# Startup loads of the layer weights and of the broadcast bias and parameter rows: their semaphores and the waits on them

A Trainium2 kernel in raw Bass, reviewed for correctness before it was run.

## The reference

~~~python
import numpy as np
import jax
import jax.numpy as jnp
def _softmax(x, axis=-1):
    return jax.nn.softmax(x, axis=axis)
def _gelu(x):
    return jax.nn.gelu(x, approximate=True)
def _silu(x):
    return jax.nn.silu(x)
def _sigmoid(x):
    return jax.nn.sigmoid(x)
def _layernorm(x, axis=-1, eps=1e-05):
    m = jnp.mean(x, axis=axis, keepdims=True)
    v = jnp.var(x, axis=axis, keepdims=True)
    return (x - m) / jnp.sqrt(v + eps)
def _scatter_add(tgt, idx, src, axis=0):
    return tgt.at[idx].add(src)
def _segment_sum(src, seg, n):
    return jax.ops.segment_sum(src, seg, n)
kernel_name = 'mk_adj_resnorm_d2_adj_r2_8384bf'
def setup_inputs(seed: int=0):
    np.random.seed(seed)
    _w = jnp.asarray
    def _rec_inputs():
        import jax
        import jax.numpy as jnp
        _gk = jax.random.key(seed)
        x = -0.0005207 + 1.001 * jax.random.normal(jax.random.fold_in(_gk, 1), (8, 2048, 64), jnp.float32)
        _w = (1.0 + jnp.arange(2048, dtype=jnp.float32)) ** (-0.5)
        _w = _w / _w.mean()
        _pij = jnp.clip(0.00390625 * _w[:, None] * _w[None, :], 0.0, 1.0)
        _a = jax.random.uniform(jax.random.fold_in(_gk, 2), (2048, 2048)) < _pij
        adj = _a.astype(jnp.int32)
        return (x, adj)
    x, adj = _rec_inputs()
    def _L0_gnn_setup():
        import jax, jax.numpy as jnp
        import numpy as np
        B, N, FIN, FOUT = (8, 2048, 64, 64)
        NEG_SLOPE = 0.01
        key = jax.random.key(seed)
        k1, k2, k3, k4, k5 = jax.random.split(key, 5)
        inp = jax.random.normal(k1, (B, N, FIN), dtype=jnp.float32)
        adj = jax.random.randint(k2, (N, N), 0, 2, dtype=jnp.int32)
        W_w = jax.random.normal(k3, (FOUT, FIN), dtype=jnp.float32) * (1.0 / np.sqrt(FIN))
        W_b = jax.random.normal(k4, (FOUT,), dtype=jnp.float32) * 0.01
        a = jax.random.normal(k5, (2 * FOUT, N), dtype=jnp.float32) * (1.414 / np.sqrt(2 * FOUT + N))
        return {'inp': inp, 'adj': adj, 'W_w': W_w, 'W_b': W_b, 'a': a}
    _L0_gnn_all = _L0_gnn_setup()
    _L0_gnn_in = {k: v for k, v in _L0_gnn_all.items() if k in ('W_w', 'W_b', 'a')}
    del _L0_gnn_all
    def _L1_gnn_setup():
        import jax, jax.numpy as jnp
        import numpy as np
        NEG = -1e+16
        LN_EPS = 1e-05
        def _gat_layer(h, mask, b):
            scores = jnp.einsum('...nd,...md->...nm', h, h)
            scores = jnp.where(mask, scores, NEG)
            attn = jax.nn.softmax(scores, axis=-1)
            return jnp.einsum('...nm,...md->...nd', attn, h) + b
        key = jax.random.key(seed)
        ks = jax.random.split(key, 6)
        B, N, C, H, D = (8, 1024, 64, 4, 64)
        x = jax.random.normal(ks[0], (B, N, C), dtype=jnp.float32)
        graph = jax.random.randint(ks[1], (N, N), 0, 2, dtype=jnp.int32)
        bnd_h = float(np.sqrt(6.0 / (C + D)))
        Wh = jax.random.uniform(ks[2], (H, D, C), jnp.float32, -bnd_h, bnd_h)
        bh = jnp.zeros((H, D), jnp.float32)
        bnd_o = float(np.sqrt(6.0 / (H * D + D)))
        Wo = jax.random.uniform(ks[3], (D, H * D), jnp.float32, -bnd_o, bnd_o)
        bo = jnp.zeros((D,), jnp.float32)
        gamma = jnp.ones((D,), jnp.float32)
        beta = jnp.zeros((D,), jnp.float32)
        return {'x': x, 'graph': graph, 'Wh': Wh, 'bh': bh, 'Wo': Wo, 'bo': bo, 'gamma': gamma, 'beta': beta}
    _L1_gnn_all = _L1_gnn_setup()
    _L1_gnn_in = {k: v for k, v in _L1_gnn_all.items() if k in ('Wh', 'bh', 'Wo', 'bo', 'gamma', 'beta')}
    del _L1_gnn_all
    return {'x': x, 'adj': adj, 'L0_gnn_W_w': _L0_gnn_in['W_w'], 'L0_gnn_W_b': _L0_gnn_in['W_b'], 'L0_gnn_a': _L0_gnn_in['a'], 'L1_gnn_Wh': _L1_gnn_in['Wh'], 'L1_gnn_bh': _L1_gnn_in['bh'], 'L1_gnn_Wo': _L1_gnn_in['Wo'], 'L1_gnn_bo': _L1_gnn_in['bo'], 'L1_gnn_gamma': _L1_gnn_in['gamma'], 'L1_gnn_beta': _L1_gnn_in['beta']}
def reference(x, adj, L0_gnn_W_w, L0_gnn_W_b, L0_gnn_a, L1_gnn_Wh, L1_gnn_bh, L1_gnn_Wo, L1_gnn_bo, L1_gnn_gamma, L1_gnn_beta):
    import jax
    import jax.numpy as jnp
    def _L0_gnn_ref(inp, adj, W_w, W_b, a):
        import jax, jax.numpy as jnp
        import numpy as np
        B, N, FIN, FOUT = (8, 2048, 64, 64)
        NEG_SLOPE = 0.01
        h = jnp.einsum('bnf,of->bno', inp, W_w) + W_b
        h = h.at[:, 0, :].set(0.0)
        mask = (adj[1:, :] > 0).astype(h.dtype)
        neigh = jnp.einsum('ji,bjf->bif', mask, h[:, :N - 1, :])
        s = jnp.einsum('bif,fi->bi', h, a[:FOUT]) + jnp.einsum('bif,fi->bi', neigh, a[FOUT:])
        s = s.at[:, 0].set(0.0)
        hsum = h.sum(axis=1)
        h_prime = s[:, :, None] * hsum[:, None, :]
        return jnp.where(h_prime >= 0, h_prime, NEG_SLOPE * h_prime)
    def _L1_gnn_ref(x, graph, Wh, bh, Wo, bo, gamma, beta):
        import jax, jax.numpy as jnp
        import numpy as np
        NEG = -1e+16
        LN_EPS = 1e-05
        def _gat_layer(h, mask, b):
            scores = jnp.einsum('...nd,...md->...nm', h, h)
            scores = jnp.where(mask, scores, NEG)
            attn = jax.nn.softmax(scores, axis=-1)
            return jnp.einsum('...nm,...md->...nd', attn, h) + b
        B, N, C = x.shape
        H, D, _ = Wh.shape
        mask = graph + jnp.eye(N, dtype=graph.dtype) > 0
        h = jnp.einsum('bnc,hdc->bhnd', x, Wh)
        out_h = _gat_layer(h, mask[None, None], bh[None, :, None, :])
        cat = jnp.transpose(out_h, (0, 2, 1, 3)).reshape(B, N, H * D)
        z = jax.nn.leaky_relu(cat, negative_slope=0.2)
        h2 = jnp.einsum('bnk,dk->bnd', z, Wo)
        out2 = _gat_layer(h2, mask[None], bo)
        z2 = jax.nn.leaky_relu(out2, negative_slope=0.2)
        mu = jnp.mean(z2, axis=-1, keepdims=True)
        var = jnp.mean(jnp.square(z2 - mu), axis=-1, keepdims=True)
        out = (z2 - mu) * jax.lax.rsqrt(var + LN_EPS) * gamma + beta
        return out
    x = _layernorm(x + _L0_gnn_ref(x, adj, L0_gnn_W_w, L0_gnn_W_b, L0_gnn_a), axis=-1)
    x = _layernorm(x + _L1_gnn_ref(x, adj, L1_gnn_Wh, L1_gnn_bh, L1_gnn_Wo, L1_gnn_bo, L1_gnn_gamma, L1_gnn_beta), axis=-1)
    return x
_drawn_inputs = setup_inputs
def setup_inputs(seed=0):
    import zlib
    import numpy as np
    out = dict(_drawn_inputs(seed))
    spreads = {'L1_gnn_bh': (0.0, 0.1),
     'L1_gnn_bo': (0.0, 0.1),
     'L1_gnn_gamma': (1.0, 0.2),
     'L1_gnn_beta': (0.0, 0.1)}
    factors = {}
    for name, (base, spread) in spreads.items():
        noise = np.random.default_rng([zlib.crc32(name.encode()), seed]).standard_normal(out[name].shape)
        drawn = base * np.exp(spread * noise) if base else spread * noise
        out[name] = jnp.asarray(drawn.astype(out[name].dtype))
    for name, factor in factors.items():
        out[name] = (out[name] * factor).astype(out[name].dtype)
    return out
~~~

## The kernel before

This version failed with a semaphore race:

~~~text
SemaphoreRace: PE (I-4742) waits for semaphore $105 weights_loaded >= 32, which can be met by SP (I-61) (incremented it to 16), SP (I-62) (incremented it to 32) and also by SP (I-68) (incremented it to 96), SP (I-69) (incremented it to 112): on hardware the wait may pass after either.
~~~

Parts that the change does not touch are left out, as marked.

~~~python
from contextlib import ExitStack, contextmanager
import concourse.bass as bass
from concourse import mybir
ALU = mybir.AluOpType
ACT = mybir.ActivationFunctionType
AX = mybir.AxisListType
F32 = mybir.dt.float32
F16 = mybir.dt.float16
BF16 = mybir.dt.bfloat16
I32 = mybir.dt.int32
U32 = mybir.dt.uint32
P = 128
B, N, D = 8, 2048, 64
H = 4
NT = N // P
BD = B * D
BANK = 512
SCALE = 32768.0
MASKED_SCORE = 1e16
EPS = 1e-5
LAYER1 = B * H
INSTANCES = LAYER1 + B
OPERAND_DMAS = 4
G = 4
UNITS = B * NT // G
FLUSH = 8
NORM_FLUSH = 9
LOG_SCALE = 10.397207708399179
HALF = NT // 2 * D
def build(nc, x, adj, w0, b0, a, wh, bh, wo, bo, gamma, beta, out):
    ctx = ExitStack()
    with ctx:
        def sb(name, shape, dt):
            return ctx.enter_context(nc.sbuf_tensor(name, shape, dt))
        def dram(name, shape, dt):
            return nc.dram_tensor(name, shape, dt, kind="Internal").ap()
        made = {}
        def sem(name):
            if name not in made:
                made[name] = ctx.enter_context(nc.semaphore(name))
# ... lines 41 to 54 left out
        bh_rows = sb("bh_rows", [P, H, D], F32)
        rows = sb("rows", [P, 4, D], F32)
        hsum = sb("hsum", [P, BD], F32)
        s1 = sb("s1", [P, NT, B], F32)
# ... lines 59 to 99 left out
        ps = ctx.enter_context(nc.psum_tensor("ps", [P, 8, BANK], F32))
# ... lines 101 to 141 left out
            return buffer[:, u, at // 2:(at + n) // 2].bitcast(F16)
        def x_parts(u):
            return stage16(scores, u, 0, G * P).rearrange("p (s k c) -> p s k c", s=G, k=2)
        def xT_parts(u):
            return stage16(scores, u, G * P, G * P)
        def z_parts(w):
            return stage16(scores, w // 2, w % 2 * H * G * P, H * G * P)
        def z_halves(held, k, part):
            return outs[:, held, :].bitcast(F16).rearrange("p (t k d) -> p t k d", k=2, d=D)[:, 4 * k:4 * k + 4, part, :]
        def group_tmp(k):
            return scratch[:, k % 2 * 4 * D:(k % 2 + 1) * 4 * D]
        def zT_parts(u):
            return stage16(probs, u, 0, H * G * P)
        def h2_parts(w):
            return probsT_hi[:, w % 2, w // 2 * 2, :]
        def h2_part(w, part):
            return h2_parts(w).rearrange("p (s k d) -> p s k d", s=G, k=2)[:, :, part, :]
        def h2T_parts(w):
            return probsT_hi[:, w % 2, w // 2 * 2 + 1, :]
        def quads(eng, step):
            for w in range(4):
                step(w, w, 0)
            with nc.Fori(1, B - 1, engines=(eng.engine,), hint_back_edge=True) as b:
                for w in range(4):
                    step(b * 4 + w, w, b)
            for w in range(4):
                step((B - 1) * 4 + w, w, B - 1)
        def h_parts(w):
            return stage16(probs, w // 2, w % 2 * H * G * P, H * G * P)
        def hT_parts(w):
            return probsT[:, w // 2, w % 2].rearrange("p k n -> p (k n)")
        def banks16(bank, n):
            return ps[:, bank:bank + n, :].rearrange("p a n -> p (a n)").bitcast(F16)
        def within(k):
            return not isinstance(k, int) or 0 <= k < UNITS
        def centred(i):
            return a_work[i % 2][:, 2, :] if i // 2 % 2 == 0 else work2[:, i % 2, :]
        def adj_tile(k):
            return (k + 1) % NT
        def adjacent(t, i):
            return mask[:, t * N + i * P:t * N + (i + 1) * P]
        def high_bank(half):
            return ps[:, 4 + half, :].bitcast(BF16)
        def turns(g, u):
            return (g - u) * 8 + 16
        def out_slot(tt):
            return ps[:, 6 + tt // 4 % 2, tt % 4 * D:(tt % 4 + 1) * D]
        def products(u):
            return ps[:, 2 + 2 * u:4 + 2 * u, :].rearrange("p a n -> p (a n)").rearrange("p (s h d) -> p s h d", s=G, h=H)
        def by_tiles(parts, part):
            return parts.rearrange("p (h s k d) -> p s h k d", h=H, s=G, k=2)[:, :, :, part, :]
        def stores(k, w):
            return (k - w) * 4
        def pairs(k, u):
            return (k - u) * 8
        def by_tile(ap):
            return ap.rearrange("p (t c) -> p t c", c=D)
        def over_features(ap):
            return ap.rearrange("p (t o) -> p t o", o=1).to_broadcast([P, NT, D])
        def parameter(k):
            return rows[:, k:k + 1, :].to_broadcast([P, NT, D])
        def x1_of(b):
            return col(xs, b, NT * D)
        def y_of(b):
            return (hi_lo[:, 0].bitcast(F32), lo_hi[:, 0].bitcast(F32), v_parts[:, 0].bitcast(F32), operands[:, 2, 1].bitcast(F32),
                    hi_lo[:, 1].bitcast(F32), lo_hi[:, 1].bitcast(F32), outs[:, 0], outs[:, 1])[b]
        def sum_of(b):
            return ps[:, 2 * b:2 * b + 2, :].rearrange("p a n -> p (a n)") if b < 4 else x1_of(b)
        def ln_of(k, b):
            return ln[:, k, b * NT:(b + 1) * NT]
        def squares(b):
            return scores[:, 0, b % 2 * NT * D:(b % 2 + 1) * NT * D]
        def group_at(back, lag, second):
            if back(lag) and back(lag)[2] % 4 == 3:
                old, held, tt = back(lag)
                return old, held, tt // 4, (old - (LAYER1 if second else 0)) * 4 + tt // 4 + 1
            return None
        def group_bank(k):
            return ps[:, 6 + k % 2, 0:4 * D]
        def group_out(held, k):
            return outs[:, held, k * 4 * D:(k + 1) * 4 * D]
        def group_squares(k):
            return operands[:, 2, 0, k % 2 * 8 * D:(k % 2 + 1) * 8 * D].bitcast(F32)
        def over_four(ap):
            return ap.rearrange("p (t o) -> p t o", o=1).to_broadcast([P, 4, D])
        def once(eng, made, n):
            eng.wait_ge(sem(f"n_{made}"), n)
        @block.sync
        def _(sp):
            sp.dma_start(w_nat[0:D, 0:D], w0).then_inc(sem("w0_loaded"), 16)
            sp.wait_ge(sem("twice_cleared"), 1)
            for k in range(2):
                sp.dma_start(w0_twice[k * D:(k + 1) * D, k * D:(k + 1) * D], w0).then_inc(sem("w0_loaded"), 16)
                sp.dma_start(w0_twice[k * D:(k + 1) * D, P + k:P + k + 1], b0.rearrange("(c o) -> c o", o=1)).then_inc(sem("w0_loaded"), 16)
            sp.dma_start(a_in, a).then_inc(sem("a_loaded"), 16)
            def load_x(q):
                w = slice(q * G * D, (q + 1) * G * D)
                sp.dma_start(xs[:, :].rearrange("p (b n) -> p b n", b=B)[:, :, w],
                             x.rearrange("b (p t) c -> p b (t c)", t=NT)[:, :, w]).then_inc(sem(f"x_loaded{q}"), 16)
            def load_adj(k):
                t = adj_tile(k)
                sp.dma_start(adj_slots[k % 3], adj.rearrange("(p t) m -> p (t m)", t=NT)[:, t * N:(t + 1) * N]).then_inc(sem(f"adj_loaded{k % 3}"), 16)
            load_x(0)
            load_adj(0)
            sp.dma_start(w_nat[:, D:3 * D].rearrange("p (k c) -> p k c", k=2),
                         wh.rearrange("(k h) d c -> (h d) k c", k=2)).then_inc(sem("weights_loaded"), 16)
            sp.dma_start(w_nat[0:D, 3 * D:7 * D], wo).then_inc(sem("weights_loaded"), 16)
            load_x(1)
            load_adj(1)
            sp.dma_start(bh_rows[:, :, :].rearrange("p h d -> p (h d)"),
                         bh.rearrange("h d -> (h d)").rearrange("(o n) -> o n", o=1).to_broadcast([P, H * D])).then_inc(sem("weights_loaded"), 16)
            for k, row in enumerate((b0, bo, gamma, beta)):
                sp.dma_start(rows[:, k, :], row.rearrange("(o c) -> o c", o=1).to_broadcast([P, D])).then_inc(sem("weights_loaded"), 16)
            load_x(2)
            load_adj(2)
            load_x(3)
            for k in range(3, NT):
                sp.wait_ge(sem("mask_made"), k - 2)
                load_adj(k)
                if k == 12:
                    sp.wait_ge(sem("lo_made"), NT)
                    sp.wait_ge(sem("shift_cleared"), 1)
                    sp.wait_ge(sem("hi_made"), NT)
                    for lo, hi in ((0, 112), (112, 127)):
                        sp.dma_start(shifted[lo + 1:hi + 1, 0:BD], h_hi[lo:hi, (NT - 1) * BD:NT * BD]).then_inc(sem("shifted_in"), 16)
                        sp.dma_start(shifted[lo + 1:hi + 1, BD:2 * BD], h_lo[lo:hi, (NT - 1) * BD:NT * BD]).then_inc(sem("shifted_in"), 16)
            def store_h(b, w):
                sp.wait_ge(sem("p1_lo"), b * 4 + w + 1)
                sp.dma_start(h_d[:, b * H:(b + 1) * H, w * G * P:(w + 1) * G * P] if isinstance(b, int) else
                             h_d[:, bass.ts(b, H), w * G * P:(w + 1) * G * P],
                             h_parts(w).rearrange("p (h n) -> p h n", h=H)).then_inc(sem(f"h_stored{w}"), 16)
            def store_hT(b, w):
                sp.wait_ge(sem("p1_hT_a"), b * 4 + w + 1)
                sp.wait_ge(sem("p1_hT_b"), b * 4 + w + 1)
                sp.dma_start((hT_d[b * H * P:(b + 1) * H * P, w * G * P:(w + 1) * G * P] if isinstance(b, int) else
                              hT_d[bass.ts(b, H * P), w * G * P:(w + 1) * G * P]).rearrange("(h q) n -> q h n", h=H),
                             hT_parts(w).rearrange("p (h n) -> p h n", h=H)).then_inc(sem(f"hT_stored{w}"), 16)
            def serve_units(b):
                for w in range(4):
                    store_h(b, w)
                    store_hT(b, w)
            with sp.Fori(0, B - 1) as b:
                serve_units(b)
            def load_part(i, parity, k):
                s = sem(f"operands{parity}")
                if k == 3:
                    sp.dma_start(v_parts[:, parity, :], h_d[:, i, :] if isinstance(i, int) else h_d[:, bass.ds(i, 1), :]).then_inc(s, 16)
                    return
                to, row, at, rows_ = ((hi_lo, 0, 0, P), (lo_hi, 0, D, D), (lo_hi, D, 0, D))[k]
                at = i * P + at
                sp.dma_start(to[row:row + rows_, parity, :],
                             hT_d[at:at + rows_, :] if isinstance(i, int) else hT_d[bass.ds(at, rows_), :]).then_inc(s, 16)
            for w in range(4):
                sp.wait_ge(sem(f"h_stored{w}"), 4 * (UNITS - 4))
                sp.wait_ge(sem(f"hT_stored{w}"), 4 * (UNITS - 4))
            for k in range(OPERAND_DMAS):
                load_part(0, 0, k)
            serve_units(B - 1)
            for k in range(OPERAND_DMAS):
                load_part(1, 1, k)
            for w in range(4):
                sp.wait_ge(sem(f"h_stored{w}"), 4 * UNITS)
                sp.wait_ge(sem(f"hT_stored{w}"), 4 * UNITS)
            def store_z(i, p, base=0):
                sp.wait_ge(sem("out_copied"), i * 4 + 4)
                gate(sp, "sp")
                sp.dma_start(z_d[:, i - base, :] if isinstance(i, int) else z_d[:, bass.ds(i - base, 1), :], outs[:, p, :]).then_inc(sem(f"z_stored{p}"), 16)
            def tile_step(g, i, t, p, back, second):
                u = t % 2
                for half in range(2):
                    if back(2):
                        sp.wait_ge(sem(f"low{half}"), g - 1)
                        gate(sp, "sp")
                        if half == 0:
                            since(sp, sem("weighed"), g - 3)
                            gate(sp, "sp")
                        w = slice(half * N // 2, (half + 1) * N // 2)
                        sp.dma_start_transpose(lowT[:, u, w].rearrange("p (c q) -> p c q", q=P), low[:, u, w]).then_inc(sem(f"low_turned{half}{u}"), 16)
                k = t - 3
                if 0 <= k < OPERAND_DMAS and not (isinstance(i, int) and i in (0, LAYER1 - 1, LAYER1, INSTANCES - 1)):
                    if k == 0:
                        sp.wait_ge(sem("high_weighed"), i * NT)
                        gate(sp, "sp")
                        sp.wait_ge(sem("weighed"), i * NT)
                        gate(sp, "sp")
                    load_part(i + 1, 1 - p, k)
                if t == 10 and not (isinstance(i, int) and i in (0, LAYER1, INSTANCES - 1)):
                    store_z(i - 1, 1 - p, LAYER1 if second else 0)
                if t == 14 and second and isinstance(i, int) and i == INSTANCES - 1:
                    sp.wait_ge(sem("weighed"), i * NT)
                    sp.wait_ge(sem("high_weighed"), i * NT)
                    for b in range(4):
                        load_y(b)
            def load_y(b):
                sp.wait_ge(sem(f"z_stored{b % 2}"), 8 * (LAYER1 + b - b % 2) + 16)
                sp.dma_start(y_of(b), z_d[:, b, :]).then_inc(sem(f"y_loaded{b}"), 16)
            def load_z(b, w):
                sp.dma_start(z_parts(w).bitcast(F32).rearrange("p (h n) -> p h n", h=H),
                             z_d[:, b * H:(b + 1) * H, w * G * D:(w + 1) * G * D] if isinstance(b, int) else
                             z_d[:, bass.ts(b, H), w * G * D:(w + 1) * G * D]).then_inc(sem(f"z_in{w}"), 16)
            def store_h2(b, w):
                sp.wait_ge(sem("p2_lo"), b * 4 + w + 1)
                gate(sp, "sp")
                sp.dma_start(h_d[:, LAYER1 + b, w * G * P:(w + 1) * G * P] if isinstance(b, int) else
                             h_d[:, bass.ds(b + LAYER1, 1), w * G * P:(w + 1) * G * P],
                             h2_parts(w)).then_inc(sem(f"h2_stored{w}"), 16)
            def store_h2T(b, w):
                sp.wait_ge(sem("p2_hT"), b * 4 + w + 1)
                gate(sp, "sp")
                sp.dma_start(hT_d[(LAYER1 + b) * P:(LAYER1 + b + 1) * P, w * G * P:(w + 1) * G * P] if isinstance(b, int) else
                             hT_d[bass.ts(b + LAYER1, P), w * G * P:(w + 1) * G * P],
                             h2T_parts(w)).then_inc(sem(f"h2T_stored{w}"), 16)
            def p2_step(k, w, b):
                if within(k + 4):
                    sp.wait_ge(sem("p2_zT"), k + 1)
                    gate(sp, "sp")
                    load_z(b + 1, w)
                if within(k - 3):
                    store_h2T(b if w == 3 else b - 1, (w + 1) % 4)
                if within(k - 2):
                    store_h2(b if w >= 2 else b - 1, (w + 2) % 4)
            unrolled(sp, tile_step, 0, LAYER1)
            for b in range(4):
# ... lines 365 to 398 left out
        def _(pool):
# ... lines 400 to 428 left out
            pool.tensor_copy(bias.rearrange("p (b h) d -> p b (h d)", h=H),
                             bh_rows[:, :, :].rearrange("p (o h) d -> p o (h d)", o=1).to_broadcast([P, B, H * D])).then_inc(sem("bias_made"), 1)
            def mask_step(t):
                m = col(mask, t, N)
# ... lines 433 to 464 left out
        def _(pe):
# ... lines 466 to 475 left out
            turned.then_inc(sem("a_turned"), 1)
            pe.wait_ge(sem("weights_loaded"), 16 * 2)
            for k in range(2):
                pe.transpose(ps[0:D, 0, D + k * P:D + (k + 1) * P], w_nat[:, D + k * D:D + (k + 1) * D], ident[:, :])
# ... lines 480 to 697 left out
                    old, held, tt = back(1)
                    if isinstance(i, int) and i == 0 and t <= 2:
                        act.wait_ge(sem(f"h_stored{2 * t - 2}"), 4 * UNITS)
                        act.wait_ge(sem(f"h_stored{2 * t - 1}"), 4 * UNITS)
                    act.wait_ge(sem("max_shifted"), g)
                    since(act, sem("turned1"), g - 2)
                    since(act, sem("low1"), g - 2)
                    act.activation(probs[:, 1 - u, :], scores[:, 1 - u, :], ACT.Exp, bias=shifted_max[:, 1 - u:2 - u], scale=-1.0,
                                   accum_out=row_sum[:, held, tt:tt + 1]).then_inc(sem("exp_done"), 1)
                if group_at(back, 5, second) and not second:
                    old, held, k, n = group_at(back, 5, second)
                    act.wait_ge(sem("out_biased"), n)
                    act.activation(group_bank(k), group_tmp(k), ACT.Copy, scale=0.2).then_inc(sem("out_fifth"), 1)
                if group_at(back, 6, second) and not second:
                    old, held, k, n = group_at(back, 6, second)
                    act.wait_ge(sem("out_leaky"), n)
                    if k == 0:
                        since(act, sem(f"z_stored{held}"), (old - held) * 8)
                    act.copy(z_halves(held, k, 0), by_tile(group_bank(k))).then_inc(sem("out_high"), 1)
                if second and group_at(back, 5, second):
                    old, held, k, n = group_at(back, 5, second)
                    act.wait_ge(sem("n_biased"), n)
                    act.activation(group_bank(k), group_out(held, k), ACT.Copy, scale=0.2).then_inc(sem("n_fifth"), 1)
                if second and group_at(back, 7, second):
                    old, held, k, n = group_at(back, 7, second)
                    act.wait_ge(sem("n_centred"), n)
                    act.square(group_squares(k), group_bank(k)).then_inc(sem("n_squared"), 1)
                if back(2):
                    if isinstance(i, int) and i == 0 and t <= 3:
                        act.wait_ge(sem(f"hT_stored{t - 2}"), 4 * UNITS)
                    if second and isinstance(i, int) and i == LAYER1 and t < 4:
                        act.wait_ge(sem(f"h2_stored{2 + u}"), 4 * UNITS)
                        act.wait_ge(sem(f"h2T_stored{2 + u}"), 4 * UNITS)
                    since(act, sem("high_weighed"), g - 3)
                    act.wait_ge(sem("turned1"), g - 1)
                    act.copy(highT[:, u, N // 2:N], high_bank(1)).then_inc(sem("high_copied1"), 1)
            unrolled(act, tile_step, 0, LAYER1)
            def copy_zT(k, u):
                act.wait_ge(sem("p2_zT"), k + 1)
                since(act, sem("p2_h"), k - 1)
                act.copy(zT_parts(u)[:, 0:2 * G * P], banks16(2 * u, 1)).then_inc(sem("p2_zT_a"), 1)
            def p2_step(k, w, b):
                u = w % 2
                if within(k + 1):
                    copy_zT(k + 1, 1 - u)
                act.wait_ge(sem("p2_h"), k + 1)
                since(act, sem("p2_turned"), k - 1)
                since(act, sem(f"h2_stored{w}"), (k - w) * 4)
                act.copy(h2_part(w, 0), ps[:, 4 + u, 0:G * D].rearrange("p (s d) -> p s d", s=G)).then_inc(sem("p2_hi"), 1)
            copy_zT(0, 0)
            quads(act, p2_step)
            unrolled(act, tile_step, LAYER1, B)
            def square_x(b):
                once(act, "centred2", b + 1)
                if b >= 2:
                    once(act, "ssq2", b - 1)
                act.square(squares(b), sum_of(b)).then_inc(sem("n_squared2"), 1)
            def scale_x(b):
                once(act, "root2", b // 4 + 1)
                for t in range(NT):
                    w = slice(t * D, (t + 1) * D)
                    scaled = act.activation(x1_of(b)[:, w], sum_of(b)[:, w], ACT.Copy, scale=ln_of(5, b)[:, t:t + 1])
                scaled.then_inc(sem(f"n_done{b}"), 1)
            for b in range(5):
                square_x(b)
            scale_x(0)
            square_x(5)
            scale_x(1)
            square_x(6)
            scale_x(2)
            square_x(7)
            scale_x(3)
            scale_x(6)
        @block.vector
        def _(dve):
            def low_x(k):
                dve.wait_ge(sem(f"x_loaded{k // 4}"), 16)
                dve.wait_ge(sem("hi_made"), k + 1)
                dve.scalar_tensor_tensor(pair(col(h_lo, k, BD)), x_btc[:, :, k, :], node_on[:, k:k + 1], pair(col(h_hi, k, BD)),
                                         ALU.mult, ALU.subtract).then_inc(sem("lo_made"), 1)
            def make_mask(k):
                dve.wait_ge(sem(f"adj_loaded{k % 3}"), k // 3 * 16 + 16)
                dve.tensor_scalar(col(mask, adj_tile(k), N).rearrange("p (t q) -> p t q", t=NT),
                                  adj_slots[k % 3].rearrange("p (q t) -> p t q", t=NT), 0.0, None, ALU.is_gt).then_inc(sem("mask_made"), 1)
            dve.wait_ge(sem("pool_const"), 7)
            low_x(0)
            make_mask(0)
            dve.wait_ge(sem("weights_turned"), 1)
            dve.memset(ps[:, 7, 0:NT + 4], 0.0).then_inc(sem("degree_cleared"), 1)
            dve.wait_ge(sem("w0T2_cleared"), 1)
            for k in range(2):
                dve.tensor_copy(w0T2[k * D:(k + 1) * D, k * D:(k + 1) * D], ps[0:D, 0, 0:D]).then_inc(sem("weights_copied"), 1)
            for k, wT in enumerate((ps[0:D, 0, D:D + H * D], ps[0:D, 1, 0:H * D])):
                for half in range(2):
                    w = slice(half * D, (half + 1) * D)
                    dve.tensor_copy(w16[w, k, 0, :], wT).then_inc(sem("w16_hi"), 1)
                dve.wait_ge(sem("w16_hi"), 2 * k + 2)
                for half in range(2):
                    w = slice(half * D, (half + 1) * D)
                    dve.tensor_tensor(w16[w, k, 1, :], wT, w16[0:D, k, 0, :], ALU.subtract).then_inc(sem("w16_lo"), 1)
            b0_all = rows[:, 0:1, :].to_broadcast([P, B, D])
            dve.wait_ge(sem("a_copied"), 4)
            for k in range(NT):
                if k:
                    low_x(k)
                    make_mask(k)
                v = work[:, k % 2, :]
                dve.tensor_tensor(pair(v), x_btc[:, :, k, :], aT[:, k:k + 1, 0:D].to_broadcast([P, B, D]), ALU.mult).then_inc(sem("s1_prod"), 1)
                dve.wait_ge(sem("s1_prod"), k + 1)
                dve.tensor_reduce(s1[:, k, :], pair(v), AX.X, ALU.add).then_inc(sem("s1_made"), 1)
            dve.wait_ge(sem("weights_loaded"), 16 * 7)
            dve.wait_ge(sem("degree_ready"), 1)
            dve.wait_ge(sem("c_copied"), 1)
            dve.tensor_copy(x_sums, ps[:, 7, NT:NT + 4].rearrange("p (g o) -> p g o", o=1).to_broadcast([P, 4, P])).then_inc(sem("x_sums_made"), 1)
            dve.tensor_tensor(shares[:, :], ps[:, 7, 0:NT], c12[:, :, 1], ALU.mult).then_inc(sem("share_product"), 1)
            dve.wait_ge(sem("share_product"), 1)
            dve.tensor_tensor(shares[:, :], shares[:, :], c12[:, :, 0], ALU.add).then_inc(sem("shares_made"), 1)
            dve.wait_ge(sem("shares_made"), 1)
            dve.wait_ge(sem("s1_made"), NT)
            dve.tensor_tensor(s1[:, :, :], s1[:, :, :], shares[:, :].rearrange("p (t o) -> p t o", o=1).to_broadcast([P, NT, B]),
                              ALU.add).then_inc(sem("s1_made"), 1)
            def over(ap):
                return ap.rearrange("p (b o) -> p b o", o=1).to_broadcast([P, B, D])
            def spread(i):
                v, sm = i % 2, small[:, :, i % 2 * B:(i % 2 + 1) * B]
                dve.wait_ge(sem("a_squared"), i + 1)
                dve.tensor_reduce(sm[:, 2, :], pair(a_work[v][:, 3, :]), AX.X, ALU.add).then_inc(sem("a_ssq"), 1)
            def variance(i):
                sm = small[:, :, i % 2 * B:(i % 2 + 1) * B]
                dve.wait_ge(sem("a_ssq"), i + 1)
                dve.tensor_scalar(sm[:, 2, :], sm[:, 2, :], 1.0 / D, EPS, ALU.mult, ALU.add).then_inc(sem("a_var"), 1)
            for i0 in range(0, NT, 2):
                dve.wait_ge(sem("neigh_ready"), 1 if i0 < 3 else max(2, i0 - 3))
                both = [(i, a_work[i % 2], small[:, :, i % 2 * B:(i % 2 + 1) * B]) for i in (i0, i0 + 1)]
                for i, w, sm in both:
                    dve.tensor_tensor(pair(w[:, 0, :]), pair(ps[:, i % 8, :]), aT[:, i:i + 1, D:P].to_broadcast([P, B, D]),
                                      ALU.mult).then_inc(sem("neigh_free"), 1)
                if i0 == 0:
                    dve.wait_ge(sem("hsum_ready"), 1)
                    dve.scalar_tensor_tensor(pair(hsum[:, :]), b0_all, float(N - 1), pair(ps[:, 7, :]),
                                             ALU.mult, ALU.add).then_inc(sem("hsum_copied"), 1)
                    dve.wait_ge(sem("s1_made"), NT + 1)
                    dve.wait_ge(sem("hsum_copied"), 1)
                for i, w, sm in both:
                    dve.wait_ge(sem("neigh_free"), i + 1)
                    dve.tensor_reduce(sm[:, 0, :], pair(w[:, 0, :]), AX.X, ALU.add).then_inc(sem("s2_made"), 1)
                for i, w, sm in both:
                    dve.wait_ge(sem("s2_made"), i + 1)
                    dve.tensor_tensor(sm[:, 1, :], sm[:, 0, :], s1[:, i, :], ALU.add).then_inc(sem("s_sum"), 1)
                for i, w, sm in both:
                    dve.wait_ge(sem("s_sum"), i + 1)
                    dve.tensor_scalar(sm[:, 1, :], sm[:, 1, :], node_on[:, i:i + 1], None, ALU.mult).then_inc(sem("s_made"), 1)
                for i, w, sm in both:
                    dve.wait_ge(sem("s_made"), i + 1)
                    dve.tensor_tensor(pair(w[:, 0, :]), pair(hsum[:, :]), over(sm[:, 1, :]), ALU.mult).then_inc(sem("hp"), 1)
                if i0:
                    for i in (i0 - 2, i0 - 1):
                        spread(i)
                    for i in (i0 - 2, i0 - 1):
                        variance(i)
                for i, w, sm in both:
                    dve.wait_ge(sem("hp"), i + 1)
                    dve.scalar_tensor_tensor(w[:, 1, :], w[:, 0, :], 0.01, w[:, 0, :], ALU.mult, ALU.max).then_inc(sem("hp_leaky"), 1)
                for i, w, sm in both:
                    dve.wait_ge(sem("hp_leaky"), i + 1)
                    dve.tensor_tensor(pair(w[:, 1, :]), pair(w[:, 1, :]), x_btc[:, :, i, :], ALU.add).then_inc(sem("a_y"), 1)
                for i, w, sm in both:
                    dve.wait_ge(sem("a_y"), i + 1)
                    dve.tensor_reduce(sm[:, 0, :], pair(w[:, 1, :]), AX.X, ALU.add).then_inc(sem("a_mean"), 1)
                for i, w, sm in both:
                    dve.wait_ge(sem("a_mean"), i + 1)
                    since(dve, sem("x1_done"), i - 3)
                    dve.scalar_tensor_tensor(pair(centred(i)), over(sm[:, 0, :]), -1.0 / D, pair(w[:, 1, :]),
                                             ALU.mult, ALU.add).then_inc(sem("a_centred"), 1)
            for i in (NT - 2, NT - 1):
                spread(i)
            for i in (NT - 2, NT - 1):
                variance(i)
            def copy_hT(k, w):
                dve.wait_ge(sem("p1_hT"), k + 1)
                since(dve, sem(f"hT_stored{w}"), stores(k, w))
                dve.tensor_copy(hT_parts(w)[:, 2 * G * P:4 * G * P], banks16(7, 1)).then_inc(sem("p1_hT_b"), 1)
            def p1_step(k, w, b):
                u = w % 2
                dve.wait_ge(sem("p1_hi"), k + 1)
                dve.tensor_tensor(by_tiles(h_parts(w), 1), products(u), by_tiles(h_parts(w), 0), ALU.subtract).then_inc(sem("p1_lo"), 1)
                if within(k - 1):
                    copy_hT(k - 1, (w + 3) % 4)
            quads(dve, p1_step)
            copy_hT(UNITS - 1, 3)
            def tile_step(g, i, t, p, back, second):
                u = t % 2
                for c in range(2):
                    if t < NT:
                        dve.wait_ge(sem(f"scores{c}"), g + 1)
                        if c == 0:
                            since(dve, sem("exp_done"), g - 1)
                        else:
                            dve.wait_ge(sem("masked0"), g + 1)
                        gate(dve, "dve")
                        w = slice(c * 2 * BANK, (c + 1) * 2 * BANK)
                        start = 3.0e38 if c == 0 else neg_max0[:, u:u + 1]
                        dve.tensor_tensor_reduce(scores[:, u, w], ps[:, 2 * c:2 * c + 2, :].rearrange("p a n -> p (a n)"),
                                                 mask[:, t * N + c * 2 * BANK:t * N + (c + 1) * 2 * BANK], -1.0, start, ALU.add, ALU.min,
                                                 (neg_max0 if c == 0 else neg_max)[:, u:u + 1]).then_inc(sem(f"masked{c}"), 1)
                if t < NT:
                    dve.wait_ge(sem("masked1"), g + 1)
                    dve.tensor_scalar(shifted_max[:, u:u + 1], neg_max[:, u:u + 1], LOG_SCALE, None, ALU.add).then_inc(sem("max_shifted"), 1)
                if back(2):
                    if isinstance(i, int) and i == 0 and t <= 3:
                        dve.wait_ge(sem(f"hT_stored{t - 2}"), 4 * UNITS)
                    dve.wait_ge(sem("turned0"), g - 1)
                    since(dve, sem("high_weighed"), g - 3)
                    if second and isinstance(i, int) and i == LAYER1 and t < 4:
                        dve.wait_ge(sem(f"h2_stored{u}"), 4 * UNITS)
                        dve.wait_ge(sem(f"h2T_stored{u}"), 4 * UNITS)
                    dve.tensor_copy(highT[:, u, 0:N // 2], high_bank(0)).then_inc(sem("high_copied0"), 1)
                    old, held, tt = back(2)
                    if tt % 4 == 3:
                        dve.wait_ge(sem("exp_done"), g - 1)
                        dve.reciprocal(row_inv[:, held, tt - 3:tt + 1], row_sum[:, held, tt - 3:tt + 1]).then_inc(sem("inverse"), 1)
                if back(4) and back(4)[2] % 4 == 3:
# ... lines 920 to 927 left out
                    for tt in range(4 * k, 4 * k + 4):
                        added = dve.scalar_tensor_tensor(outs[:, held, tt * D:(tt + 1) * D] if second else group_tmp(k)[:, tt % 4 * D:(tt % 4 + 1) * D], out_slot(tt), row_inv[:, held, tt:tt + 1],
                                                         rows[:, 1, :] if second else bias[:, old, :] if isinstance(old, int) else bias[:, bass.ds(old, 1), :].rearrange("p o d -> p (o d)"),
                                                         ALU.mult, ALU.add)
                    added.then_inc(sem("n_biased" if second else "out_biased"), 1)
# ... lines 933 to 945 left out
            def normalize(back, second):
# ... lines 947 to 957 left out
                if group_at(back, 7, second):
                    old, held, k, n = group_at(back, 7, second)
                    dve.wait_ge(sem("n_squared"), n)
                    dve.tensor_tensor(by_tile(group_out(held, k)), by_tile(group_bank(k)),
                                      rows[:, 2:3, :].to_broadcast([P, 4, D]), ALU.mult).then_inc(sem("out_copied"), 1)
                if group_at(back, 9, second):
                    old, held, k, n = group_at(back, 9, second)
# ... lines 965 to 1042 left out
_INS = ['x', 'adj', 'L0_gnn_W_w', 'L0_gnn_W_b', 'L0_gnn_a', 'L1_gnn_Wh', 'L1_gnn_bh', 'L1_gnn_Wo', 'L1_gnn_bo',
        'L1_gnn_gamma', 'L1_gnn_beta']
def kernel(**inputs):
# ... lines 1046 to 1051 left out
    for name in _INS:
        v = _np.ascontiguousarray(inputs[name])
        arrays[f"in_{name}"] = v
        args.append(nc.dram_tensor(f"in_{name}", v.shape, _mybir.dt.from_np(v.dtype), kind="ExternalInput").ap())
    args.append(nc.dram_tensor("out_0", (B, N, D), F32, kind="ExternalOutput").ap())
# ... lines 1057 to 1060 left out
~~~

## The change

The seven startup DMAs that shared `weights_loaded` are split by consumer. The two matrix loads (`wh`, `wo`) keep `weights_loaded`, which the tensor engine waits on before its transposes. The five broadcast rows (`bh`, `b0`, `bo`, `gamma`, `beta`) move to a new `rows_loaded`, which the vector engine waits on before it uses a row. Each wait then asks for the full total of its own semaphore, so no unrelated DMA can satisfy it.

~~~diff
--- before.py
+++ after.py
@@ -248,11 +248,11 @@
             sp.dma_start(w_nat[0:D, 3 * D:7 * D], wo).then_inc(sem("weights_loaded"), 16)
             load_x(1)
             load_adj(1)
             sp.dma_start(bh_rows[:, :, :].rearrange("p h d -> p (h d)"),
-                         bh.rearrange("h d -> (h d)").rearrange("(o n) -> o n", o=1).to_broadcast([P, H * D])).then_inc(sem("weights_loaded"), 16)
+                         bh.rearrange("h d -> (h d)").rearrange("(o n) -> o n", o=1).to_broadcast([P, H * D])).then_inc(sem("rows_loaded"), 16)
             for k, row in enumerate((b0, bo, gamma, beta)):
-                sp.dma_start(rows[:, k, :], row.rearrange("(o c) -> o c", o=1).to_broadcast([P, D])).then_inc(sem("weights_loaded"), 16)
+                sp.dma_start(rows[:, k, :], row.rearrange("(o c) -> o c", o=1).to_broadcast([P, D])).then_inc(sem("rows_loaded"), 16)
             load_x(2)
             load_adj(2)
             load_x(3)
             for k in range(3, NT):
@@ -804,9 +804,9 @@
                 v = work[:, k % 2, :]
                 dve.tensor_tensor(pair(v), x_btc[:, :, k, :], aT[:, k:k + 1, 0:D].to_broadcast([P, B, D]), ALU.mult).then_inc(sem("s1_prod"), 1)
                 dve.wait_ge(sem("s1_prod"), k + 1)
                 dve.tensor_reduce(s1[:, k, :], pair(v), AX.X, ALU.add).then_inc(sem("s1_made"), 1)
-            dve.wait_ge(sem("weights_loaded"), 16 * 7)
+            dve.wait_ge(sem("rows_loaded"), 16 * 5)
             dve.wait_ge(sem("degree_ready"), 1)
             dve.wait_ge(sem("c_copied"), 1)
             dve.tensor_copy(x_sums, ps[:, 7, NT:NT + 4].rearrange("p (g o) -> p g o", o=1).to_broadcast([P, 4, P])).then_inc(sem("x_sums_made"), 1)
             dve.tensor_tensor(shares[:, :], ps[:, 7, 0:NT], c12[:, :, 1], ALU.mult).then_inc(sem("share_product"), 1)
~~~

## The check

The check is the build for the chip, then a run in the instruction-level simulator with its race detector on. The run must end, and the outputs must be finite and agree with the reference within bounds. The ways it can end:

A. it passes
B. a data race: two accesses to the same memory (SBUF, PSUM or DRAM) that nothing orders, a PSUM bank conflict among them
C. a semaphore race: a wait that different increments can meet, or an increment or clear that is not ordered with a wait and can change what the wait sees
D. deadlock or hang: instructions wait on each other for ever, whether the build finds the cycle, the simulator stops, or the run times out
E. NaN or inf turns up in an output or on the way
F. wrong values: finite, but they differ from the reference by more than the check allows
G. a read of memory that was never written or still holds another tile's data, or an access out of bounds
H. the build refuses the kernel: no space, an operand or instruction that the hardware rules do not allow, or a check of the builder such as low-precision accumulation
I. the chip stops the program with an error

## The review, before the run

**Old fault.** Seven DMAs raised `weights_loaded` by 16 each, while PE waited for 32. By the Trainium skill's DMA page, DMAs finish independently and partial counts do not show which bytes have landed. Any mix of row loads could therefore reach 32 before `w_nat` was filled.

**`weights_loaded` now.** Two increments remain: `w_nat[:, D:3 * D]` from `wh` and `w_nat[0:D, 3 * D:7 * D]` from `wo`. Both are issued once, outside any loop, so the total is 32. `pe.wait_ge(sem("weights_loaded"), 16 * 2)` needs both, and no other visible increment can meet it. The reported race is closed.

**`rows_loaded`.** There is one increment for `bh_rows` and four from the loop over `(b0, bo, gamma, beta)`, so 5 × 16 = 80. `dve.wait_ge(sem("rows_loaded"), 16 * 5)` asks for exactly 80. Both statements run once, so no trip count can drift.

**Ordering lost by the split.** The old DVE wait for 112 also covered the two `w_nat` loads. DVE does not read `w_nat` in the visible code. It reads the PE transposes in `ps` after `weights_turned`, and PE issues those after its own wait. Nothing is lost there.

**Readers of `rows`.** `b0_all` is first read in the `hsum` operation when `i0 == 0`, after the new wait in DVE program order. The `rows[:, 1, :]` and `rows[:, 2:3, :]` uses are much later on the same engine. These are safe.

**Reader of `bh_rows` (least trust).** Pool copies it into `bias` with `pool.tensor_copy(bias...)`, and the lines that order this copy are not shown.
- If a hidden wait asked `weights_loaded` for 48 or 112, it would never pass now, because the total stops at 32. That would be a deadlock.
- If Pool instead waits on something DVE signals after its row wait, such as `x_sums_made` or a later product, the order carries over unchanged.
- A change that renames the semaphore would be expected to follow all its waits. The PE and DVE waits are the only ones visible, so the second reading is likelier.

**Semaphore budget.** The split adds one name. The failing message places `weights_loaded` at $105. It is the sixth name created in the visible sync block, which suggests numbering from about 100. The skill overview gives 256 per core, leaving roughly 156. The visible names come to about 135 to 140, and the hidden parts add more. The room may be tight, but nothing visible shows it exhausted.

**Issue order.** The SP DMA order, destinations, shapes and dtypes are untouched. No SP wait refers to either semaphore, so the startup queue cannot block on the change directly.

**Similar counters nearby.**
- `adj_loaded{k % 3}` is safe. Load k ≥ 3 is issued after `mask_made >= k - 2`, so the mask that consumed the slot's earlier load is done.
- `x_loaded{q}` has one DMA each and a wait of 16.
- `h_stored{w}` gains 16 per batch. Seven batches give 112 = `4 * (UNITS - 4)` and eight give 128 = `4 * UNITS`.
- `stores(k, w)` gives 16·b for k = 4b + w, matching the earlier stores from that slot.
- `operands{parity}` gets four DMAs per instance. Mid-loop reloads wait on `high_weighed` and `weighed`.
- `w0_loaded` carries five DMAs and its wait is not shown.

**Numerics.** No arithmetic changes, so a new wrong value could only come from a premature read.

**Residual risk.** The earlier run was stopped by an early wait, so a second race later in the program could have been hidden. The visible store and reload counters give no sign of one.

Chances: A 0.63, B 0.08, C 0.11, D 0.07, E 0.01, F 0.04, G 0.01, H 0.05, I 0.00.

Forecast: A

## The result

The version deadlocked.

~~~text
DeadlockException: Deadlock detected!
simulate(): machine quiescent with 22 timeline(s) still parked — deadlock:
  core 0 I-17705: parked on SemWait { wait: SyncWait { sync_type: semaphore, id: 219, ant_name: Some("a_centred"), wait_mode: sem_ge_imm, wait_value: Some(1), wait_reg: None }, receive_overhead_ns: 8 }
  core 0 I-17707: parked on DeviceAcquire { device: Engine { engine: Activation, component: WAIT_STAGE }, role: OTHER, parts: DeviceParts { mask: 65535, mode: 0 } }
  core 0 I-17709: parked on DeviceAcquire { device: Engine { engine: Activation, component: WAIT_STAGE }, role: OTHER, parts: DeviceParts { mask: 65535, mode: 0 } }
  core 0 I-17710: parked on DeviceAcquire { device: Engine { engine: Activation, component: WAIT_STAGE }, role: OTHER, parts: DeviceParts { mask: 65535, mode: 0 } }
  core 0 I-17711: parked on DeviceAcquire { device: Engine { engine: Activation, component: WAIT_STAGE }, role: OTHER, parts: DeviceParts { mask: 65535, mode: 0 } }
  core 0 I-17712: parked on DeviceAcquire { device: Engine { engine: Activation, component: WAIT_STAGE }, role: OTHER, parts: DeviceParts { mask: 65535, mode: 0 } }
  core 0 I-17713: parked on DeviceAcquire { device: Engine { engine: Activation, component: WAIT_STAGE }, role: OTHER, parts: DeviceParts { mask: 65535, mode: 0 } }
  core 0 I-17714: parked on DeviceAcquire { device: Engine { engine: Activation, component: WAIT_STAGE }, role: OTHER, parts: DeviceParts { mask: 65535, mode: 0 } }
  core 0 I-17715: parked on DeviceAcquire { device: Engine { engine: Activation, component: WAIT_STAGE }, role: OTHER, parts: DeviceParts { mask: 65535, mode: 0 } }
  core 0 I-17720: parked on DeviceAcquire { device: Engine { engine: Activation, component: ISSUE_QUEUE }, role: OTHER, parts: DeviceParts { mask: 65535, mode: 0 } }
  core 0 I-20145: parked on SemWait { wait: SyncWait { sync_type: semaphore, id: 107, ant_name: Some("adj_loaded1"), wait_mode: sem_ge_imm, wait_value: Some(80), wait_reg: None }, receive_overhead_ns: 7 }
  core 0 I-20146: parked on DeviceAcquire { device: Engine { engine: DVE, component: WAIT_STAGE }, role: OTHER, parts: DeviceParts { mask: 65535, mode: 0 } }
  core 0 I-20148: parked on DeviceAcquire { device: Engine { engine: DVE, component: WAIT_STAGE }, role: OTHER, parts: DeviceParts { mask: 65535, mode: 0 } }
  core 0 I-20150: parked on DeviceAcquire { device: Engine { engine: DVE, component: WAIT_STAGE }, role: OTHER, parts: DeviceParts { mask: 65535, mode: 0 } }
  core 0 I-2407: parked o
~~~

## The repair

A later version passed the same check. Against the failing version:

~~~diff
--- before.py
+++ after.py
@@ -793,19 +793,21 @@
                     dve.tensor_copy(w16[w, k, 0, :], wT).then_inc(sem("w16_hi"), 1)
                 dve.wait_ge(sem("w16_hi"), 2 * k + 2)
                 for half in range(2):
                     w = slice(half * D, (half + 1) * D)
                     dve.tensor_tensor(w16[w, k, 1, :], wT, w16[0:D, k, 0, :], ALU.subtract).then_inc(sem("w16_lo"), 1)
             b0_all = rows[:, 0:1, :].to_broadcast([P, B, D])
             dve.wait_ge(sem("a_copied"), 4)
             for k in range(NT):
                 if k:
-                    low_x(k)
+                    for j in (2 * k - 1, 2 * k):
+                        if j < NT:
+                            low_x(j)
                     make_mask(k)
                 v = work[:, k % 2, :]
                 dve.tensor_tensor(pair(v), x_btc[:, :, k, :], aT[:, k:k + 1, 0:D].to_broadcast([P, B, D]), ALU.mult).then_inc(sem("s1_prod"), 1)
                 dve.wait_ge(sem("s1_prod"), k + 1)
                 dve.tensor_reduce(s1[:, k, :], pair(v), AX.X, ALU.add).then_inc(sem("s1_made"), 1)
             dve.wait_ge(sem("rows_loaded"), 16 * 5)
             dve.wait_ge(sem("degree_ready"), 1)
             dve.wait_ge(sem("c_copied"), 1)
             dve.tensor_copy(x_sums, ps[:, 7, NT:NT + 4].rearrange("p (g o) -> p g o", o=1).to_broadcast([P, 4, P])).then_inc(sem("x_sums_made"), 1)
~~~

## Why

**Code order on the two engines.**
- **SP.** `for k in range(3, NT)` runs `sp.wait_ge(sem("mask_made"), k - 2)`, then `load_adj(k)`. On trip 12 it then runs `sp.wait_ge(sem("lo_made"), NT)`, two more waits and four `shifted` DMAs. Only after those come trip 13 and `load_adj(13)`.
- **DVE.** `low_x(0)` and `make_mask(0)` come first. Each later trip k of the `s1` loop runs `low_x(k)`, then `make_mask(k)`. `low_x(14)` and `low_x(15)` therefore stand after `make_mask(13)`.

**Arithmetic.** `make_mask(k)` waits on `adj_loaded{k % 3}` for `k // 3 * 16 + 16`. The reported wait, `adj_loaded1` at 80, needs k % 3 = 1 and k // 3 = 4, so it is `make_mask(13)`. The loads on that semaphore are k = 1, 4, 7, 10 and 13, and the fifth brings it to 80.

**Who waits for whom.** DVE has passed `make_mask(12)`, so load 12 has landed and SP is past it. DVE has also issued `low_x(0)` to `low_x(13)`, so `lo_made` can reach 14 at most. SP needs `NT` = 16 before it reaches `load_adj(13)`. DVE needs that load before it reaches `low_x(14)`. Neither can move. `mask_made` is not the obstacle: trip 13 needs 11, and 13 masks precede this point.

The Activation entry parked on `a_centred` >= 1 is downstream. DVE raises that semaphore only after the `s1` loop.

**Not caused by the change.** The diff renames a semaphore on five DMA increments (two source lines) and one DVE wait. The SP trip-12 block and the DVE loop are identical in the version before, so the same circle stood there. That run ended with the race report instead. No run of the old version with only the race check off is shown.

**Repair.** `for j in (2 * k - 1, 2 * k)` with `if j < NT` issues two low parts per trip. Trips 1 to 7 issue 1 to 14, and trip 8 issues 15 before `make_mask(8)`. With `low_x(0)`, that makes 16. `make_mask(8)` needs load 8, which SP issues on trip 8, before the block. The other inputs do not reopen the circle: `low_x(12)` to `low_x(15)` need `x_loaded3`, and `load_x(3)` is issued before the SP loop. They also need `hi_made` up to 16, whose producer lies in lines left out; that this count arrives is known from the passing run alone.

This is a cure, not a silenced check, because the cyclic dependency itself is gone. The repair leaves the `rows_loaded` lines alone. They concern the earlier race and have no part in the deadlock, and the passing version keeps them.

**Not settled.** The printed tool text breaks off before any entry that can be recognised as SP's. SP's position at `lo_made` follows from the code and from the repair, not from a printed line. The output also does not show the producer of `hi_made`.

## On a chip

It would hang on a chip as well. The circle lies in program order and semaphore counts, not in timing or a checker's rule: SP must pass its `lo_made` wait before it issues `load_adj(13)`, and VectorE's queue is strict FIFO. The Trainium skill's "Debugging Trainium Hangs" lists unsatisfiable semaphore waits as a cause of kernel hangs; no chip run is shown.

## The review in hindsight

The step that went wrong is "`adj_loaded{k % 3}` is safe. Load k ≥ 3 is issued after `mask_made >= k - 2`, so the mask that consumed the slot's earlier load is done." It proves that a slot is not overwritten too early. It assumes without checking that every load is eventually issued. The SP loop has a second set of waits under `if k == 12:`, and the review never mentions `lo_made`.

All the needed lines were printed: `sp.wait_ge(sem("lo_made"), NT)` stands before `load_adj(13)`, and in the DVE loop `low_x(k)` is followed by `make_mask(k)`. Asking which DVE trip makes `lo_made` 16 gives trip 15, which lies behind `make_mask(13)` and its load.

"No SP wait refers to either semaphore, so the startup queue cannot block on the change" is true only of a direct wait, and it covers only the change. The residual risk was framed as "a second race later in the program", although the old report could equally have hidden a deadlock. D received 0.07, and the one deadlock the review describes is a hidden Pool wait guarding `bh_rows`; the passing repair needed no change there.

## What to carry to other kernels

When a fix removes the report that ended the last run, trace the unchanged code for progress too, since an older fault may be next. For every wait inside a producer's loop, find the consumer instruction that raises the count to the awaited value, then check that neither it nor anything before it in its engine's program order needs what the producer issues after the wait. A ring of slots that is safe against early overwriting can still deadlock, so check both directions. Here a wait for all 16 counts stood three loads before the end of a stream that its own signaller consumed in lockstep.
